# A change to a kernel

A Trainium2 kernel in Tile. Each change is traced through the code before it is run; then its result is given, and at the end why.

## The kernel

This version passes the check below.

~~~python
from contextlib import ExitStack
import concourse.bass as bass
import concourse.tile as tile
from concourse import mybir
from concourse.ap import dram_disjoint_views
from concourse.masks import make_identity, make_upper_triangular
from concourse._compat import with_exitstack
F32 = mybir.dt.float32
I32 = mybir.dt.int32
BF16 = mybir.dt.bfloat16
F32R = mybir.dt.float32r
DRAM = bass.MemoryType.DRAM
AF = mybir.ActivationFunctionType
OP = mybir.AluOpType
AX = mybir.AxisListType
PSUM = bass.MemoryType.PSUM
P = 128
LEAKY_SLOPE = 0.2
LN_EPS = 1e-5
@with_exitstack
def kernel_body(
    ctx: ExitStack,
    tc: tile.TileContext,
    x: bass.AP,
    adj: bass.AP,
    adj_t: bass.AP,
    gnn0_wt: bass.AP,
    gnn0_b: bass.AP,
    gate_w: bass.AP,
    gate_b: bass.AP,
    ffn0_w1: bass.AP,
    ffn0_w2: bass.AP,
    ffn0_w3: bass.AP,
    gnn1_w: bass.AP,
    gnn1_a: bass.AP,
    router_w1: bass.AP,
    router_b1: bass.AP,
    router_w2: bass.AP,
    router_b2: bass.AP,
    ffn1_w1: bass.AP,
    ffn1_b1: bass.AP,
    ffn1_w2: bass.AP,
    ffn1_b2: bass.AP,
    ffn1_w3: bass.AP,
    ffn1_b3: bass.AP,
    out: bass.AP,
):
    nc = tc.nc
    N, D = x.shape
    E0, _, H0 = ffn0_w1.shape
    E1, _, H1 = ffn1_w1.shape
    RH = router_w1.shape[1]
    KD = D // P
    NT = -(-N // P)
    NP = NT * P
    NF = N // P
    BT = 4
    CHUNKS = [list(range(t, min(t + BT, NT))) for t in range(0, NT, BT)]
    GRAPH = [CHUNKS[:3]]
    while sum(map(len, GRAPH)) < len(CHUNKS):
        c = sum(map(len, GRAPH))
        GRAPH.append(CHUNKS[c : c + (2 if len(CHUNKS) - c > 2 else 1)])
    DL = D - 1
    assert RH == P and D == KD * P
    def rows(t):
        return min(P, N - t * P)
    SLOTS0 = (2 * N - E0) // P + E0
    S1 = 2 * P
    SLOTS1 = (2 * N - E1) // S1 + E1
    FAR = 1 << 20
    const = ctx.enter_context(tc.tile_pool(name="const", bufs=1))
    keep = ctx.enter_context(tc.tile_pool(name="keep", bufs=1))
    dram = ctx.enter_context(tc.tile_pool(name="dram", bufs=1, space=DRAM))
    work = ctx.enter_context(tc.tile_pool(name="work", bufs=2))
    ps_mm = ctx.enter_context(tc.tile_pool(name="ps_mm", bufs=4, space=PSUM))
    ps_acc = ctx.enter_context(tc.tile_pool(name="ps_acc", bufs=4, space=PSUM))
    xs = keep.tile([P, NT, D], F32, name="xs")
    hd = dram.tile([NP, D], F32, name="hd")
    lists = [
        dram.tile([E * NP + 2 * P, 3], I32, name=f"list{i}") for i, E in enumerate((E0, E1))
    ]
    views = [dram_disjoint_views(li[:, :], 2 * NT) for li in lists]
    zd = dram.tile([2 * NP, D], F32, name="zd")
    zviews = dram_disjoint_views(zd[:, :], max(SLOTS0, 2 * SLOTS1))
    if NF < NT:
        nc.vector.memset(xs[:, NF, :], 0.0)
        nc.sync.dma_start(xs[: N - NF * P, NF, :], x[NF * P :, :])
    for blk in CHUNKS:
        full = [t for t in blk if t < NF]
        nc.sync.dma_start(
            xs[:, full[0] : full[-1] + 1, :],
            x[full[0] * P : (full[-1] + 1) * P, :].rearrange("(t p) d -> p t d", p=P),
        )
    def row_bc(v, name):
        n = v.shape[0]
        t = const.tile([P, n], F32, name=name)
        nc.scalar.dma_start(t, bass.AP(tensor=v.tensor, offset=v.offset, ap=[[0, P], [1, n]]))
        return t
    def by_chunk(w, name):
        t = const.tile([P, w.shape[0] // P, w.shape[1]], F32, name=name)
        nc.scalar.dma_start(t, w.rearrange("(k p) m -> p k m", p=P))
        return t
    w0t, w0r = by_chunk(gnn0_wt, "w0t"), row_bc(gnn0_wt[DL, :], "w0r")
    w1t, w1r = by_chunk(gnn1_w, "w1t"), row_bc(gnn1_w[DL, :], "w1r")
    gw = by_chunk(gate_w, "gw")
    gb = row_bc(gate_b, "gb")
    a_bc = row_bc(gnn1_a[D:], "a_bc")
    rw1 = by_chunk(router_w1, "rw1")
    rb1 = const.tile([P, 1], F32, name="rb1")
    nc.scalar.dma_start(rb1, router_b1.rearrange("(p o) -> p o", o=1))
    rw2 = const.tile([P, E1], F32, name="rw2")
    nc.scalar.dma_start(rw2, router_w2)
    rb2 = row_bc(router_b2, "rb2")
    ident = const.tile([P, P], F32, name="ident")
    make_identity(nc, ident)
    half = const.tile([P, BT], F32, name="half")
    nc.vector.memset(half, -0.5)
    ones = const.tile([P, P], F32, name="ones")
    nc.vector.memset(ones, 1.0)
    ones_h = const.tile([P, P], BF16, name="ones_h")
    nc.vector.memset(ones_h, 1.0)
    before_h = const.tile([P, P], BF16, name="before_h")
    make_upper_triangular(nc, before_h, val=1.0, diag=False)
    def iota(name, shape, pattern, base, mult, dtype=F32):
        t = const.tile(shape, dtype, name=name)
        nc.gpsimd.iota(t, pattern=pattern, base=base, channel_multiplier=mult,
                       allow_small_or_imprecise_dtypes=True)
        return t
    rev = iota("rev", [P, BT, E0], [[0, BT], [-1, E0]], E0, 0)
    start_e = iota("start_e", [P, BT, E0], [[0, BT], [NP, E0]], 0, 0)
    def slot_numbers(name, size, back):
        t = const.tile([P, 4], F32, name=name)
        nc.gpsimd.iota(t[:, 0:2], pattern=[[-back, 2]], base=0, channel_multiplier=1, allow_small_or_imprecise_dtypes=True)
        nc.gpsimd.iota(t[:, 2:3], pattern=[[0, 1]], base=0, channel_multiplier=size, allow_small_or_imprecise_dtypes=True)
        nc.vector.tensor_scalar(t[:, 3:4], t[:, 0:1], float(back), None, op0=OP.is_lt)
        return t
    slot_p = slot_numbers("slot_p", P, 2)
    slot_p1 = slot_numbers("slot_p1", S1, 3)
    where = const.tile([P, NT, 2, 3], I32, name="where")
    nc.gpsimd.iota(where, pattern=[[2 * P, NT], [1, 2], [0, 3]], base=0, channel_multiplier=2)
    nc.gpsimd.iota(where[:, :, :, 1], pattern=[[P, NT], [0, 2]], base=0, channel_multiplier=1)
    where_w = where.bitcast(F32)[:, :, :, 2]
    none = const.tile([P, 1], F32, name="none")
    nc.vector.tensor_scalar(none, slot_p[:, 0:1], float(N - NF * P), None, op0=OP.is_ge)
    some = const.tile([P, 1], F32, name="some")
    nc.vector.tensor_scalar(some, none, -1.0, 1.0, op0=OP.mult, op1=OP.add)
    nc.vector.tensor_scalar(none, none, float(FAR), None, op0=OP.mult)
    with tc.tile_pool(name="init", bufs=1) as init:
        idle = init.tile([P, (E0 * NP + 2 * P) // P, 3], I32, name="idle")
        nc.vector.memset(idle, 0)
        nc.vector.memset(idle[:, :, 0], FAR)
        for li in lists:
            nc.gpsimd.dma_start(li.rearrange("(p c) w -> p c w", p=P), idle[:, : li.shape[0] // P, :])
        zrow = init.tile([2, D], F32, name="zrow")
        nc.vector.memset(zrow, 0.0)
        if N < NP:
            nc.gpsimd.dma_start(zd[2 * N :, :], zrow[: 2 * (NP - N), :])
    def norm(ts):
        n = len(ts)
        st = work.tile([P, BT, 6], F32, name="ln_st")
        mv = work.tile([P, BT, 2], F32, name="ln_mv")
        for i, t in enumerate(ts):
            nc.vector.bn_stats(st[:, i, :], xs[:, t, :])
            nc.vector.bn_aggr(mv[:, i, :], st[:, i, :])
        rstd = work.tile([P, BT], F32, name="ln_rstd")
        nc.vector.tensor_scalar(rstd[:, :n], mv[:, :n, 1], LN_EPS, None, op0=OP.add)
        nc.gpsimd.tensor_tensor(rstd[:, :n], rstd[:, :n], half[:, :n], op=OP.pow)
        nmr = work.tile([P, BT], F32, name="ln_nmr")
        nc.vector.scalar_tensor_tensor(nmr[:, :n], mv[:, :n, 0], -1.0, rstd[:, :n], op0=OP.mult, op1=OP.mult)
        h = work.tile([P, BT, D], F32, name="ln_h")
        for i, t in enumerate(ts):
            nc.scalar.activation(h[:, i, :], xs[:, t, :], AF.Identity, bias=nmr[:, i : i + 1],
                                 scale=rstd[:, i : i + 1])
        return h
    def dispatch(blk, logits, E, rows_of, seen, second_softmax):
        n, t0 = len(blk), blk[0]
        def col(name):
            return work.tile([P, BT], F32, name=name)[:, :n]
        def full(name):
            return work.tile([P, BT, E0], F32, name=name)[:, :n, :E]
        def bc(c):
            return c[:, :, None].to_broadcast([P, n, E])
        rv = rev[:, :n, :E]
        m, s, p = col("t_m"), col("t_s"), full("t_p")
        nc.vector.tensor_reduce(m, logits, AX.X, OP.max)
        nc.vector.tensor_tensor(p, logits, bc(m), op=OP.subtract)
        nc.scalar.activation(p, p, AF.Exp)
        nc.vector.tensor_reduce(s, p, AX.X, OP.add)
        nc.vector.reciprocal(s, s)
        nc.vector.tensor_tensor(p, p, bc(s), op=OP.mult)
        v, hot = [], []
        for i in range(2):
            vi, ki, eq = col(f"t_v{i}"), col(f"t_k{i}"), full(f"t_h{i}")
            nc.vector.tensor_reduce(vi, p, AX.X, OP.max)
            nc.vector.tensor_tensor(eq, p, bc(vi), op=OP.is_equal)
            nc.vector.tensor_tensor(eq, eq, rv, op=OP.mult)
            nc.vector.tensor_reduce(ki, eq, AX.X, OP.max)
            nc.vector.tensor_tensor(eq, rv, bc(ki), op=OP.is_equal)
            if i == 0:
                nc.vector.scalar_tensor_tensor(p, eq, -2.0, p, op0=OP.mult, op1=OP.add)
            v.append(vi)
            hot.append(eq)
        if second_softmax:
            nc.vector.tensor_sub(v[1], v[1], v[0])
            nc.scalar.activation(v[1], v[1], AF.Exp)
            nc.vector.memset(v[0], 1.0)
        nc.vector.tensor_add(s, v[0], v[1])
        nc.vector.reciprocal(s, s)
        for i in range(2):
            nc.vector.tensor_mul(where_w[:, t0 : t0 + n, i], v[i], s)
        took = work.tile([P, BT, E0], BF16, name="t_took")[:, :n, :E]
        nc.vector.tensor_tensor(took, hot[0], hot[1], op=OP.add)
        if blk[-1] >= NF:
            nc.vector.tensor_scalar(took[:, n - 1, :], took[:, n - 1, :], some, None, op0=OP.mult)
        yield
        ps = ps_mm.tile([P, 512], F32, name="mm")
        pos = ps[:, : n * E].rearrange("p (t e) -> p t e", e=E)
        nc.tensor.matmul(pos, ones_h, seen[:, None, :].to_broadcast([P, n, E]), start=True, stop=False)
        for i in range(n - 1):
            nc.tensor.matmul(pos[:, i + 1 :, :], ones_h, took[:, i : i + 1, :].to_broadcast([P, n - 1 - i, E]),
                             start=False, stop=False)
        nc.tensor.matmul(pos, before_h, took, start=False, stop=True)
        at = full("t_at")
        nc.vector.tensor_tensor(at, pos, start_e[:, :n, :E], op=OP.add)
        sums = work.tile([P, E0], BF16, name="t_sums")[:, :E]
        with nc.allow_low_precision("counts up to the number of tiles"):
            nc.vector.tensor_reduce(sums, took.rearrange("p t e -> p e t"), AX.X, OP.add)
        nc.vector.tensor_tensor(seen, seen, sums, op=OP.add)
        idx = work.tile([P, 2, BT], I32, name="t_idx")
        for i in range(2):
            nc.vector.tensor_tensor(hot[i], hot[i], at, op=OP.mult)
            nc.vector.tensor_reduce(v[i], hot[i], AX.X, OP.add)
            if blk[-1] >= NF:
                nc.vector.tensor_scalar(v[i][:, n - 1 :], v[i][:, n - 1 :], none, None, op0=OP.max)
            nc.vector.tensor_copy(idx[:, i, :n], v[i])
        for j in range(n):
            for i in range(2):
                nc.gpsimd.indirect_dma_start(
                    out=rows_of[2 * (t0 + j) + i],
                    out_offset=bass.IndirectOffsetOnAxis(ap=idx[:, i, j : j + 1], axis=0),
                    in_=where[:, t0 + j, i, :], in_offset=None, bounds_check=E * NP - 1, oob_is_err=False,
                )
    def slot_table(E, seen, size, slot_p):
        ps = ps_acc.tile([P, 512], F32, name="acc")
        nc.tensor.matmul(ps[:, :E], ones_h, seen, start=True, stop=True)
        def small(name, w=E, dtype=F32):
            return work.tile([P, w], dtype, name=name, bufs=1)
        end, d = small("s_end"), small("s_d")
        nt = small("s_nt", E, I32)
        nc.vector.tensor_scalar(nt, ps[:, :E], float(size - 1), None, op0=OP.add)
        nc.vector.tensor_scalar(nt, nt, size.bit_length() - 1, None, op0=OP.arith_shift_right)
        nc.vector.tensor_copy(d, nt)
        nc.vector.tensor_tensor_scan(end, ones[:, :E], d, 0.0, op0=OP.mult, op1=OP.add)
        le, hot, es = small("s_le", E + 1), small("s_hot"), small("s_es", 2)
        for i in (1, 0):
            nc.vector.tensor_scalar(le[:, 1:], end, slot_p[:, i : i + 1], None, op0=OP.is_le)
            nc.vector.tensor_reduce(es[:, i : i + 1], le[:, 1:], AX.X, OP.add)
        nc.vector.tensor_scalar(es, es, float(E - 1), None, op0=OP.min)
        nc.vector.memset(le[:, 0:1], 1.0)
        nc.vector.tensor_tensor(hot, le[:, :E], le[:, 1:], op=OP.subtract)
        nc.vector.tensor_tensor(d, end, d, op=OP.subtract)
        nc.vector.scalar_tensor_tensor(d, d, -float(size), start_e[:, 0, :E], op0=OP.mult, op1=OP.add)
        nc.vector.tensor_tensor(hot, hot, d, op=OP.mult)
        at = small("s_at", 1)
        nc.vector.tensor_reduce(at, hot, AX.X, OP.add)
        nc.vector.scalar_tensor_tensor(at, le[:, E:], float(E * NP), at, op0=OP.mult, op1=OP.add)
        out = small("s_out", 3, I32)
        nc.vector.tensor_copy(out[:, 0:1], es[:, 0:1])
        nc.vector.tensor_scalar(out[:, 1:2], at, slot_p[:, 2:3], float(E * NP), op0=OP.add, op1=OP.min)
        nc.vector.tensor_scalar(at, es[:, 0:1], es[:, 1:2], None, op0=OP.not_equal)
        nc.vector.tensor_tensor(out[:, 2:3], at, slot_p[:, 3:4], op=OP.max)
        return out
    def expert(table, s, E):
        return (nc.sync.value_load(table[s : s + 1, 0:1], min_val=0, max_val=E - 1),
                nc.sync.value_load(table[s : s + 1, 2:3], min_val=0, max_val=1))
    def load(tile_, source, which):
        e, new = which
        nc.sync.dma_start(tile_, source(bass.ds(e, 1)), cond=new, bounds_check="skip_entire_dma")
    def places(table, s, E, rows_of, size):
        at = nc.sync.value_load(table[s : s + 1, 1:2], min_val=0, max_val=E * NP)
        who = io.tile([P, size // P, 3], I32, name="who", bufs=10)
        nc.sync.dma_start(who, rows_of[bass.ds(at, size), :].rearrange("(h p) w -> p h w", p=P))
        return who
    def rows_in(who):
        n = who.shape[1]
        xg = io.tile([P, n, D], F32, name="xg")
        for h in range(n):
            nc.gpsimd.indirect_dma_start(
                out=xg[:, h, :], out_offset=None, in_=hd,
                in_offset=bass.IndirectOffsetOnAxis(ap=who[:, h, 1:2], axis=0),
            )
        return xg
    def turned(xg):
        n = xg.shape[1]
        ps = ps_mm.tile([P, KD, n * P], F32, name="mm")
        for h in range(n):
            for k in range(KD):
                nc.tensor.transpose(ps[:, k, h * P : (h + 1) * P], xg[:, h, k:D:KD], ident)
        xT = io.tile([P, KD, n * P], F32, name="xT")
        nc.scalar.copy(xT, ps)
        return xT
    def rows_out(s, who, y):
        n = who.shape[1]
        for h in range(n):
            nc.gpsimd.indirect_dma_start(
                out=zviews[n * s + h], out_offset=bass.IndirectOffsetOnAxis(ap=who[:, h, 0:1], axis=0),
                in_=y[:, h, :], in_offset=None, bounds_check=2 * NP - 1, oob_is_err=False,
            )
    def weight(who, h):
        return who.bitcast(F32)[:, h, 2:3]
    def results(blk, zp):
        n, t0 = len(blk), blk[0]
        z = zp.tile([P, BT, 2, D], F32, name="z")
        nc.sync.dma_start(z[:, :n], zd[2 * t0 * P : 2 * (t0 + n) * P, :].rearrange("(t p k) d -> p t k d", p=P, k=2))
        return z
    def load_mask(adjs, big, block, g, value, op):
        c0, c1 = block[0][0] * P, min((block[-1][-1] + 1) * P, N)
        cols, ce = c1 - c0, -(-(c1 - c0) // 2) * 2
        kr = rows(g[0])
        def tile_of(pool, dtype, name):
            return pool.tile([P, 4 * BT * P], dtype, name=name)[:, : len(g) * ce].rearrange("p (t i) -> p t i", i=ce)
        a = tile_of(adjs, I32, "adj")
        src = adj_t[g[0] * P : g[0] * P + kr * len(g), c0:c1]
        if kr == P:
            nc.sync.dma_start(a[:, :, :cols], src.rearrange("(t p) i -> p t i", p=P))
        else:
            for lo, hi in ((0, kr // 16 * 16), (kr // 16 * 16, kr)):
                nc.sync.dma_start(a[lo:hi, 0, :cols], src[lo:hi, :])
        mask = tile_of(big, F32R, "big")
        nc.vector.tensor_scalar(mask[:kr, :, :cols], a[:kr, :, :cols], value, None, op0=op)
        if ce > cols:
            nc.vector.memset(mask[:kr, :, cols:].bitcast(F32), 0.0)
        return mask
    def extended(w, r, name):
        t = const.tile([P, KD, D + 1], F32, name=name)
        nc.vector.tensor_tensor(t[:, :, :D], w, r[:, None, :].to_broadcast([P, KD, D]), op=OP.subtract)
        nc.vector.memset(t[:, : KD - 1, D:], 0.0)
        nc.vector.tensor_scalar(t[:, KD - 1, D:], slot_p[:, 0:1], float(P - 1), None, op0=OP.is_equal)
        return t
    def graph(name, prepare, value, op, wx, update, after, steps, between=None):
        with ExitStack() as st:
            y = st.enter_context(tc.tile_pool(name=f"y{name}", bufs=1)).tile([P, NT, 2, D], F32R, name=f"y{name}")
            adjs = st.enter_context(tc.tile_pool(name=f"adjs{name}", bufs=3))
            big = st.enter_context(tc.tile_pool(name=f"big{name}", bufs=3))
            tmp = st.enter_context(tc.tile_pool(name=f"tmp{name}", bufs=2))
            def finish(blk, aT):
                n, t0 = len(blk), blk[0]
                for i, t in enumerate(blk):
                    r = rows(t)
                    ps = ps_mm.tile([P, D + 1], F32, name="mm")
                    for k in range(KD):
                        nc.tensor.matmul(ps[:r], aT[:, k, i * P : i * P + r], wx[:, k, :],
                                         start=(k == 0), stop=(k == KD - 1))
                    rden = work.tile([P, 1], F32, name="rden", bufs=4)
                    nc.vector.reciprocal(rden[:r], ps[:r, D:])
                    update(t, r, ps, rden)
                    if i == 1:
                        yield
                yield
                h = norm(blk)
                nc.sync.dma_start(hd[t0 * P : (t0 + n) * P, :].rearrange("(t p) d -> p t d", p=P), h[:, :n, :])
                yield
                hT = tmp.tile([P, KD, BT * P], F32, name="hT", bufs=1)
                for k in range(KD):
                    ps = ps_mm.tile([P, BT * P], F32, name="mm")
                    for i in range(n):
                        nc.tensor.transpose(ps[:, i * P : (i + 1) * P], h[:, i, k * P : (k + 1) * P], ident)
                    nc.scalar.copy(hT[:, k, : n * P], ps[:, : n * P])
                yield
                yield from after(blk, hT)
            post, left = iter(()), 0
            for b, block in enumerate(GRAPH):
                group = max(1, 4 // len(block))
                groups = [list(range(g, min(g + group, NF))) for g in range(0, NF, group)]
                groups += [[NF]] if NF < NT else []
                if b == 0:
                    prepare(y, CHUNKS[0])
                acc = {}
                for c, blk in enumerate(block):
                    pool, nm = (ps_acc, "acc") if c < 2 else (ps_mm, "mm")
                    acc[c] = [pool.tile([P, BT * P], F32, name=nm) for _ in range(KD)]
                for gi, g in enumerate(groups):
                    if b == 0 and g[0] % BT == 0 and g[0] // BT + 1 < len(CHUNKS):
                        prepare(y, CHUNKS[g[0] // BT + 1])
                    mask = load_mask(adjs, big, block, g, value, op)
                    kr = rows(g[0])
                    for c, blk in enumerate(block):
                        i0 = c * BT * P
                        w = min(BT * P, mask.shape[2] - i0)
                        for jj, j in enumerate(g):
                            for k in range(KD):
                                for part in range(2):
                                    nc.tensor.matmul(
                                        acc[c][k][:, :w], y[:kr, j, part, k * P : (k + 1) * P], mask[:kr, jj, i0 : i0 + w],
                                        start=(j == 0 and part == 0), stop=(j == NT - 1 and part == 1),
                                    )
                    for _ in range(-(-left // (len(groups) - gi))):
                        next(post)
                        left -= 1
                assert next(post, None) is None
                parts = []
                for c, blk in enumerate(block):
                    w = min(BT * P, (block[-1][-1] + 1) * P - block[c][0] * P, N - block[c][0] * P)
                    aT = tmp.tile([P, KD, BT * P], F32, name="aT", bufs=3)
                    nc.scalar.copy(aT[:, 0, :w], acc[c][0][:, :w])
                    nc.vector.tensor_copy(aT[:, 1, :w], acc[c][1][:, :w])
                    parts.append((blk, aT))
                post, left = (x for p in parts for x in finish(*p)), steps * len(parts)
                if b == 0 and between:
                    between()
            for _ in post:
                pass
    def choose(n, lhs, rhs, E, bias):
        ps = ps_mm.tile([P, BT * P], F32, name="mm")
        for k, (a, b) in enumerate(zip(lhs, rhs)):
            nc.tensor.matmul(ps[:E, : n * P], a, b[:, : n * P], start=(k == 0), stop=(k == len(lhs) - 1))
        lt = work.tile([E0, BT * P], F32, name="lt")
        nc.scalar.copy(lt[:E, : n * P], ps[:E, : n * P])
        ps = ps_mm.tile([P, BT * P], F32, name="mm")
        for i in range(n):
            nc.tensor.transpose(ps[:, i * E : (i + 1) * E], lt[:E, i * P : (i + 1) * P], ident[:E, :E])
        logits = work.tile([P, BT, E0], F32, name="logits")[:, :n, :E]
        nc.vector.tensor_tensor(logits, ps[:, : n * E].rearrange("p (t e) -> p t e", e=E),
                                bias[:, None, :].to_broadcast([P, n, E]), op=OP.add)
        return logits
    seen0 = keep.tile([P, E0], BF16, name="seen0")
    nc.vector.memset(seen0, 0.0)
    seen1 = keep.tile([P, E1], BF16, name="seen1")
    nc.vector.memset(seen1, 0.0)
    def prepare0(y, g):
        nc.vector.memset(y[:, g[0] : g[-1] + 1, 0, DL:].bitcast(F32), 1.0)
        nc.vector.memset(y[:, g[0] : g[-1] + 1, 1, DL:].bitcast(F32), 0.0)
        h = norm(g)
        for i, t in enumerate(g):
            nc.scalar.copy(y[:, t, 0, :DL], h[:, i, :DL])
            nc.vector.tensor_tensor(y[:, t, 1, :DL], h[:, i, :DL], y[:, t, 0, :DL].bitcast(F32), op=OP.subtract)
    def update0(t, r, ps, rden):
        nc.vector.scalar_tensor_tensor(xs[:r, t, :], ps[:r, :D], rden[:r], xs[:r, t, :], op0=OP.mult, op1=OP.add)
    def after0(blk, hT):
        logits = choose(len(blk), [gw[:, k, :] for k in range(KD)], [hT[:, k, :] for k in range(KD)], E0, gb)
        yield
        yield from dispatch(blk, logits, E0, views[0], seen0, False)
        yield
    wx = {}
    def operands():
        wx[0] = extended(w0t, w0r, "w0x")
        nc.scalar.dma_start(wx[0][DL % P : DL % P + 1, DL // P, :D], gnn0_b.rearrange("(o d) -> o d", o=1))
        wx[1] = extended(w1t, w1r, "w1x")
        t = work.tile([P, BT, D], F32, name="ln_h")
        wa, wr = t[:, :KD, :], t[:, KD : KD + 1, :].rearrange("p o (k m) -> p (o k) m", k=KD)
        nc.vector.tensor_tensor(wa, w1t, a_bc[:, None, :].to_broadcast([P, KD, D]), op=OP.mult)
        wc = const.tile([P, KD], F32, name="wc")
        nc.vector.tensor_reduce(wc, wa, AX.X, OP.add)
        nc.vector.tensor_copy(wr, wc[:, :, None].to_broadcast([P, KD, P]))
        ps = ps_mm.tile([P, KD, P], F32, name="mm")
        for k in range(KD):
            nc.tensor.matmul(ps[:, k, :], wr[:, k, :], ident, start=True, stop=True)
        wa_bc = const.tile([P, D], F32, name="wa_bc")
        nc.scalar.copy(wa_bc, ps.rearrange("p k m -> p (k m)"))
        nshift = const.tile([P, 1], F32, name="nshift")
        nc.scalar.activation(t[:, 0, :], wa_bc, AF.Square, accum_out=nshift)
        root = const.tile([P, 1], F32, name="root")
        nc.vector.memset(root, 0.5)
        nc.gpsimd.tensor_tensor(nshift, nshift, root, op=OP.pow)
        nc.vector.tensor_scalar(nshift, nshift, -1.001 * D ** 0.5, 60.0, op0=OP.mult, op1=OP.add)
        nc.vector.tensor_scalar(nshift, nshift, 0.0, None, op0=OP.min)
        wx["a"], wx["c"] = wa_bc, nshift
    class Later:
        def __init__(self, i):
            self.i = i
        def __getitem__(self, at):
            return wx[self.i][at]
    graph("0", prepare0, 1.0, OP.is_equal, Later(0), update0, after0, 7, operands)
    NC0 = H0 // P
    stage = ctx.enter_context(ExitStack())
    io = stage.enter_context(tc.tile_pool(name="io", bufs=3))
    wts = stage.enter_context(tc.tile_pool(name="wts", bufs=1))
    table0 = slot_table(E0, seen0, P, slot_p)
    w0 = [
        (
            wts.tile([P, KD, H0], F32, name=f"w1_{b}"),
            wts.tile([P, KD, H0], F32, name=f"w2_{b}"),
            wts.tile([P, NC0 // 2, 2, D], F32, name=f"w3_{b}"),
        )
        for b in range(2)
    ]
    WB, BB = 3 * 2 * H1, 3 * 2 * H1 + D
    w1d = dram.tile([E1, P, BB + 2 * 2], F32, name="w1d")
    for i, w in enumerate((ffn1_w1, ffn1_w2, ffn1_w3)):
        nc.scalar.dma_start(w1d[:, :, i * 2 * H1 : (i + 1) * 2 * H1], w.rearrange("e (p k) h -> e p (k h)", k=2))
    nc.scalar.dma_start(w1d[:, :, WB:BB],
                        bass.AP(tensor=ffn1_b3.tensor, offset=ffn1_b3.offset, ap=[[D, E1], [0, P], [1, D]]))
    for i, b in enumerate((ffn1_b1, ffn1_b2)):
        nc.scalar.dma_start(w1d[:, :, BB + 2 * i : BB + 2 * i + 2], b.rearrange("e (p c) -> e p c", c=2))
    def load0_hidden(s, which):
        for i, w in enumerate((ffn0_w1, ffn0_w2)):
            load(w0[s % 2][i], lambda e: w[e].rearrange("o (p k) h -> p (o k) h", k=KD), which)
    def load0_out(s, which):
        load(w0[s % 2][2], lambda e: ffn0_w3[e].rearrange("o (a p b) d -> p (o a) b d", p=P, b=2), which)
    def hidden0(s, xT):
        ps = []
        for w in w0[s % 2][:2]:
            q = ps_mm.tile([P, NC0, P], F32, name="mm")
            for c in range(NC0):
                for k in range(KD):
                    h0 = (c // 2) * 2 * P + c % 2
                    nc.tensor.matmul(q[:, c, :], w[:, k, h0 : h0 + 2 * P - 1 : 2], xT[:, k, :],
                                     start=(k == 0), stop=(k == KD - 1))
            ps.append(q)
        hid = io.tile([P, NC0, P], F32, name="hid")
        nc.scalar.activation(hid, ps[0], AF.Silu)
        nc.vector.tensor_mul(hid, hid, ps[1])
        return hid
    def out0(s, who, hid):
        w3 = w0[s % 2][2]
        ps = ps_acc.tile([P, 512], F32, name="acc")
        for c in range(NC0):
            nc.tensor.matmul(ps[:, :D], hid[:, c, :], w3[:, c // 2, c % 2, :], start=(c == 0), stop=(c == NC0 - 1))
        y = io.tile([P, 1, D], F32, name="y")
        nc.vector.tensor_scalar(y[:, 0, :], ps[:, :D], weight(who, 0), None, op0=OP.mult)
        rows_out(s, who, y)
    who, xg, xT, hid, which = {}, {}, {}, {}, {}
    for s in range(-3, SLOTS0 + 1):
        if s + 3 < SLOTS0:
            who[s + 3] = places(table0, s + 3, E0, lists[0], P)
        if 0 <= s + 2 < SLOTS0:
            xg[s + 2] = rows_in(who[s + 2])
        if 0 <= s + 1 < SLOTS0:
            which[s + 1] = expert(table0, s + 1, E0)
            load0_hidden(s + 1, which[s + 1])
        if 0 <= s < SLOTS0:
            load0_out(s, which.pop(s))
        if 0 <= s + 1 < SLOTS0:
            xT[s + 1] = turned(xg.pop(s + 1))
        if 0 <= s < SLOTS0:
            hid[s] = hidden0(s, xT.pop(s))
        if 0 <= s - 1:
            out0(s - 1, who.pop(s - 1), hid.pop(s - 1))
    stage.close()
    stage = ctx.enter_context(ExitStack())
    zp = stage.enter_context(tc.tile_pool(name="zp", bufs=1))
    def prepare1(y, g):
        n = len(g)
        z = results(g, zp)
        for i, t in enumerate(g):
            nc.gpsimd.tensor_tensor(z[:, i, 0, :], z[:, i, 0, :], z[:, i, 1, :], op=OP.add)
            nc.vector.tensor_tensor(xs[:, t, :], xs[:, t, :], z[:, i, 0, :], op=OP.add)
        h = norm(g)
        er = work.tile([P, BT], F32, name="er")
        for i in range(n):
            prod = work.tile([P, D], F32, name="er_prod", bufs=1)
            nc.vector.scalar_tensor_tensor(prod, h[:, i, :], 1.0, wx["a"], op0=OP.mult, op1=OP.mult,
                                           accum_out=er[:, i : i + 1])
        w = work.tile([P, BT], F32, name="w")
        nc.scalar.activation(w[:, :n], er[:, :n], AF.Exp, bias=wx["c"])
        cols = y[:, g[0] : g[-1] + 1, :, :]
        nc.scalar.copy(cols[:, :, 0, DL], w[:, :n])
        nc.vector.tensor_tensor(cols[:, :, 1, DL], w[:, :n], cols[:, :, 0, DL].bitcast(F32), op=OP.subtract)
        for i, t in enumerate(g):
            nc.scalar.activation(y[:, t, 0, :DL], h[:, i, :DL], AF.Copy, scale=w[:, i : i + 1])
            nc.vector.scalar_tensor_tensor(y[:, t, 1, :DL], h[:, i, :DL], w[:, i : i + 1],
                                           y[:, t, 0, :DL].bitcast(F32), op0=OP.mult, op1=OP.subtract)
    def update1(t, r, ps, rden):
        o = work.tile([P, D], F32, name="upd")
        slope = work.tile([P, 1], F32, name="slope", bufs=4)
        nc.vector.tensor_scalar(slope[:r], rden[:r], LEAKY_SLOPE, None, op0=OP.mult)
        nc.scalar.activation(o[:r], ps[:r, :D], AF.Copy, scale=slope[:r])
        nc.vector.scalar_tensor_tensor(o[:r], ps[:r, :D], rden[:r], o[:r], op0=OP.mult, op1=OP.max)
        nc.vector.tensor_tensor(xs[:r, t, :], xs[:r, t, :], o[:r], op=OP.add)
    def after1(blk, hT):
        n = len(blk)
        rh = work.tile([P, BT * P], F32, name="rh")
        ps = ps_mm.tile([P, BT * P], F32, name="mm")
        for k in range(KD):
            nc.tensor.matmul(ps[:, : n * P], rw1[:, k, :], hT[:, k, : n * P], start=(k == 0), stop=(k == KD - 1))
        nc.scalar.activation(rh[:, : n * P], ps[:, : n * P], AF.Relu, bias=rb1)
        yield
        logits = choose(n, [rw2], [rh], E1, rb2)
        yield
        yield from dispatch(blk, logits, E1, views[1], seen1, True)
        yield
    graph("1", prepare1, 0.0, OP.not_equal, wx[1], update1, after1, 8)
    stage.close()
    NC1 = H1 // P
    io = ctx.enter_context(tc.tile_pool(name="io1", bufs=3))
    wts = ctx.enter_context(tc.tile_pool(name="wts1", bufs=1))
    table1 = slot_table(E1, seen1, S1, slot_p1)
    w1s = [wts.tile([P, BB + 2 * 2], F32, name=f"v_{b}") for b in range(3)]
    def weights1(s, i):
        return w1s[s % 3][:, i * 2 * H1 : (i + 1) * 2 * H1].rearrange("p (k h) -> p k h", k=2)
    def layer1(s, i, src):
        ps = ps_mm.tile([P, NC1, S1], F32, name="mm")
        dst = io.tile([P, NC1, S1], F32, name=f"h{i}")
        w = weights1(s, i)
        for c in range(NC1):
            for k in range(2):
                nc.tensor.matmul(ps[:, c, :], w[:, k, c : H1 : NC1], src[:, k, :], start=(k == 0), stop=(k == 1))
            nc.scalar.activation(dst[:, c, :], ps[:, c, :], AF.Relu,
                                 bias=w1s[s % 3][:, BB + 2 * i + c : BB + 2 * i + c + 1])
        return dst
    def out1(s, who, h2):
        ps = ps_acc.tile([P, 2, D], F32, name="acc")
        w = weights1(s, 2)
        for h in range(2):
            for c in range(NC1):
                nc.tensor.matmul(ps[:, h, :], h2[:, c, h * P : (h + 1) * P], w[:, c, :],
                                 start=(c == 0), stop=(c == NC1 - 1))
        y = io.tile([P, 2, D], F32, name="y")
        nc.vector.tensor_tensor(y, ps, w1s[s % 3][:, None, WB:BB].to_broadcast([P, 2, D]), op=OP.add)
        for h in range(2):
            nc.vector.tensor_scalar(y[:, h, :], y[:, h, :], weight(who, h), None, op0=OP.mult)
        rows_out(s, who, y)
    who, xg, xT, h1, h2 = {}, {}, {}, {}, {}
    for s in range(-4, SLOTS1 + 1):
        if s + 4 < SLOTS1:
            who[s + 4] = places(table1, s + 4, E1, lists[1], S1)
        if 0 <= s + 3 < SLOTS1:
            xg[s + 3] = rows_in(who[s + 3])
        if 0 <= s - 1 < SLOTS1:
            out1(s - 1, who.pop(s - 1), h2.pop(s - 1))
        if 0 <= s + 2 < SLOTS1:
            load(w1s[(s + 2) % 3], lambda e: w1d[e].rearrange("o p w -> p (o w)"), expert(table1, s + 2, E1))
        if 0 <= s < SLOTS1:
            h2[s] = layer1(s, 1, h1.pop(s))
        if 0 <= s + 1 < SLOTS1:
            h1[s + 1] = layer1(s + 1, 0, xT.pop(s + 1))
        if 0 <= s + 2 < SLOTS1:
            xT[s + 2] = turned(xg.pop(s + 2))
    for blk in CHUNKS:
        z = results(blk, io)
        for i, t in enumerate(blk):
            for k in range(2):
                nc.vector.tensor_tensor(xs[:, t, :], xs[:, t, :], z[:, i, k, :], op=OP.add)
        full = [t for t in blk if t < NF]
        nc.sync.dma_start(
            out[full[0] * P : (full[-1] + 1) * P, :].rearrange("(t p) d -> p t d", p=P),
            xs[:, full[0] : full[-1] + 1, :],
        )
        if blk[-1] >= NF:
            nc.sync.dma_start(out[NF * P :, :], xs[: N - NF * P, NF, :])
_INS = [
    ("x", "x", False), ("adj", "adj", False), ("adj_t", "adj", True),
    ("gnn0_wt", "L0_gnn_W", True), ("gnn0_b", "L0_gnn_b", False),
    ("gate_w", "L0_ffn_gate_w", False), ("gate_b", "L0_ffn_gate_b", False),
    ("ffn0_w1", "L0_ffn_w1", False), ("ffn0_w2", "L0_ffn_w2", False), ("ffn0_w3", "L0_ffn_w3", False),
    ("gnn1_w", "L1_gnn_W", False), ("gnn1_a", "L1_gnn_a", False),
    ("router_w1", "L1_ffn_router_w1", False), ("router_b1", "L1_ffn_router_b1", False),
    ("router_w2", "L1_ffn_router_w2", False), ("router_b2", "L1_ffn_router_b2", False),
    ("ffn1_w1", "L1_ffn_expert_w1", False), ("ffn1_b1", "L1_ffn_expert_b1", False),
    ("ffn1_w2", "L1_ffn_expert_w2", False), ("ffn1_b2", "L1_ffn_expert_b2", False),
    ("ffn1_w3", "L1_ffn_expert_w3", False), ("ffn1_b3", "L1_ffn_expert_b3", False),
]
def kernel(**inputs):
    import numpy as np
    import concourse.bacc as bacc
    from concourse.bass_utils import run_bass_kernel_spmd
    nc = bacc.Bacc("TRN2", target_bir_lowering=False, num_devices=1)
    arrays, args = {}, []
    for name, source, transposed in _INS:
        a = np.asarray(inputs[source])
        a = np.ascontiguousarray(a.T if transposed else a)
        arrays[f"in_{name}"] = a
        args.append(nc.dram_tensor(f"in_{name}", a.shape, mybir.dt.from_np(a.dtype), kind="ExternalInput").ap())
    shape = np.asarray(inputs["x"]).shape
    args.append(nc.dram_tensor("out_x", shape, F32, kind="ExternalOutput").ap())
    with tile.TileContext(nc) as tc:
        kernel_body(tc, *args)
    r = run_bass_kernel_spmd(nc, [arrays], core_ids=[0])
    return r.results[0]["out_x"]
~~~

## The check

Each version is built for the chip and then run in the instruction-level simulator with its race detector on. The run must end, and the outputs must be finite and agree with the reference within bounds. A version can fail by a data race, a semaphore race, a deadlock, NaN or inf, wrong values, a read of memory that it has not written, or a refusal by the build. The simulator fills memory that was never written with NaN and refuses most reads of bytes that still belong to an earlier tile. Tile gives a tile its slot at its first write; tiles of one tag take their slots in the order in which the code first writes them, while other ready work may be reordered; a deadlock over slots is found when the kernel is built.

## Change 1, to the kernel above

~~~diff
--- before.py
+++ after.py
@@ -82,15 +82,6 @@
     views = [dram_disjoint_views(li[:, :], 2 * NT) for li in lists]
     zd = dram.tile([2 * NP, D], F32, name="zd")
     zviews = dram_disjoint_views(zd[:, :], max(SLOTS0, 2 * SLOTS1))
-    if NF < NT:
-        nc.vector.memset(xs[:, NF, :], 0.0)
-        nc.sync.dma_start(xs[: N - NF * P, NF, :], x[NF * P :, :])
-    for blk in CHUNKS:
-        full = [t for t in blk if t < NF]
-        nc.sync.dma_start(
-            xs[:, full[0] : full[-1] + 1, :],
-            x[full[0] * P : (full[-1] + 1) * P, :].rearrange("(t p) d -> p t d", p=P),
-        )
     def row_bc(v, name):
         n = v.shape[0]
         t = const.tile([P, n], F32, name=name)
@@ -100,17 +91,6 @@
         t = const.tile([P, w.shape[0] // P, w.shape[1]], F32, name=name)
         nc.scalar.dma_start(t, w.rearrange("(k p) m -> p k m", p=P))
         return t
-    w0t, w0r = by_chunk(gnn0_wt, "w0t"), row_bc(gnn0_wt[DL, :], "w0r")
-    w1t, w1r = by_chunk(gnn1_w, "w1t"), row_bc(gnn1_w[DL, :], "w1r")
-    gw = by_chunk(gate_w, "gw")
-    gb = row_bc(gate_b, "gb")
-    a_bc = row_bc(gnn1_a[D:], "a_bc")
-    rw1 = by_chunk(router_w1, "rw1")
-    rb1 = const.tile([P, 1], F32, name="rb1")
-    nc.scalar.dma_start(rb1, router_b1.rearrange("(p o) -> p o", o=1))
-    rw2 = const.tile([P, E1], F32, name="rw2")
-    nc.scalar.dma_start(rw2, router_w2)
-    rb2 = row_bc(router_b2, "rb2")
     ident = const.tile([P, P], F32, name="ident")
     make_identity(nc, ident)
     half = const.tile([P, BT], F32, name="half")
@@ -145,16 +125,28 @@
     some = const.tile([P, 1], F32, name="some")
     nc.vector.tensor_scalar(some, none, -1.0, 1.0, op0=OP.mult, op1=OP.add)
     nc.vector.tensor_scalar(none, none, float(FAR), None, op0=OP.mult)
-    with tc.tile_pool(name="init", bufs=1) as init:
-        idle = init.tile([P, (E0 * NP + 2 * P) // P, 3], I32, name="idle")
-        nc.vector.memset(idle, 0)
-        nc.vector.memset(idle[:, :, 0], FAR)
+    small = {}
+    def operands():
+        small["w0"] = by_chunk(gnn0_wt, "w0t"), row_bc(gnn0_wt[DL, :], "w0r")
+        small["w1"] = by_chunk(gnn1_w, "w1t"), row_bc(gnn1_w[DL, :], "w1r")
+        small["gw"], small["gb"] = by_chunk(gate_w, "gw"), row_bc(gate_b, "gb")
+        small["a"] = row_bc(gnn1_a[D:], "a_bc")
+        small["rw1"] = by_chunk(router_w1, "rw1")
+        small["rb1"] = const.tile([P, 1], F32, name="rb1")
+        nc.scalar.dma_start(small["rb1"], router_b1.rearrange("(p o) -> p o", o=1))
+        small["rw2"] = const.tile([P, E1], F32, name="rw2")
+        nc.scalar.dma_start(small["rw2"], router_w2)
+        small["rb2"] = row_bc(router_b2, "rb2")
         for li in lists:
-            nc.gpsimd.dma_start(li.rearrange("(p c) w -> p c w", p=P), idle[:, : li.shape[0] // P, :])
-        zrow = init.tile([2, D], F32, name="zrow")
-        nc.vector.memset(zrow, 0.0)
+            nc.scalar.dma_start(li.rearrange("(p c) w -> p c w", p=P), idle[:, : li.shape[0] // P, :])
         if N < NP:
-            nc.gpsimd.dma_start(zd[2 * N :, :], zrow[: 2 * (NP - N), :])
+            nc.scalar.dma_start(zd[2 * N :, :], zrow[: 2 * (NP - N), :])
+    idle = const.tile([P, (E0 * NP + 2 * P) // P, 3], I32, name="idle")
+    nc.gpsimd.memset(idle, 0)
+    nc.gpsimd.memset(idle[:, :, 0], FAR)
+    zrow = const.tile([2, D], F32, name="zrow")
+    nc.gpsimd.memset(zrow, 0.0)
+    last = {}
     def norm(ts):
         n = len(ts)
         st = work.tile([P, BT, 6], F32, name="ln_st")
@@ -169,8 +161,8 @@
         nc.vector.scalar_tensor_tensor(nmr[:, :n], mv[:, :n, 0], -1.0, rstd[:, :n], op0=OP.mult, op1=OP.mult)
         h = work.tile([P, BT, D], F32, name="ln_h")
         for i, t in enumerate(ts):
-            nc.scalar.activation(h[:, i, :], xs[:, t, :], AF.Identity, bias=nmr[:, i : i + 1],
-                                 scale=rstd[:, i : i + 1])
+            last["h"] = nc.scalar.activation(h[:, i, :], xs[:, t, :], AF.Identity, bias=nmr[:, i : i + 1],
+                                             scale=rstd[:, i : i + 1])
         return h
     def dispatch(blk, logits, E, rows_of, seen, second_softmax):
         n, t0 = len(blk), blk[0]
@@ -337,6 +329,15 @@
         nc.vector.memset(t[:, : KD - 1, D:], 0.0)
         nc.vector.tensor_scalar(t[:, KD - 1, D:], slot_p[:, 0:1], float(P - 1), None, op0=OP.is_equal)
         return t
+    def in_turn(those):
+        those = list(those)
+        while those:
+            for one in list(those):
+                try:
+                    next(one)
+                    yield
+                except StopIteration:
+                    those.remove(one)
     def graph(name, prepare, value, op, wx, update, after, steps, between=None):
         with ExitStack() as st:
             y = st.enter_context(tc.tile_pool(name=f"y{name}", bufs=1)).tile([P, NT, 2, D], F32R, name=f"y{name}")
@@ -369,19 +370,22 @@
                 yield
                 yield from after(blk, hT)
             post, left = iter(()), 0
+            ready = [[t] for t in CHUNKS[0][:2]] + [CHUNKS[0][2:]] + CHUNKS[1:]
             for b, block in enumerate(GRAPH):
                 group = max(1, 4 // len(block))
                 groups = [list(range(g, min(g + group, NF))) for g in range(0, NF, group)]
                 groups += [[NF]] if NF < NT else []
-                if b == 0:
-                    prepare(y, CHUNKS[0])
                 acc = {}
                 for c, blk in enumerate(block):
                     pool, nm = (ps_acc, "acc") if c < 2 else (ps_mm, "mm")
                     acc[c] = [pool.tile([P, BT * P], F32, name=nm) for _ in range(KD)]
                 for gi, g in enumerate(groups):
-                    if b == 0 and g[0] % BT == 0 and g[0] // BT + 1 < len(CHUNKS):
-                        prepare(y, CHUNKS[g[0] // BT + 1])
+                    while b == 0 and ready and ready[0][0] < g[0] // BT * BT + 2 * BT:
+                        prepare(y, ready.pop(0))
+                        if between and len(ready) == len(CHUNKS) - 2:
+                            between[0]()
+                        if between and not ready:
+                            between[1]()
                     mask = load_mask(adjs, big, block, g, value, op)
                     kr = rows(g[0])
                     for c, blk in enumerate(block):
@@ -405,9 +409,7 @@
                     nc.scalar.copy(aT[:, 0, :w], acc[c][0][:, :w])
                     nc.vector.tensor_copy(aT[:, 1, :w], acc[c][1][:, :w])
                     parts.append((blk, aT))
-                post, left = (x for p in parts for x in finish(*p)), steps * len(parts)
-                if b == 0 and between:
-                    between()
+                post, left = in_turn([finish(*p) for p in parts]), steps * len(parts)
             for _ in post:
                 pass
     def choose(n, lhs, rhs, E, bias):
@@ -428,49 +430,62 @@
     seen1 = keep.tile([P, E1], BF16, name="seen1")
     nc.vector.memset(seen1, 0.0)
     def prepare0(y, g):
+        full = [t for t in g if t < NF]
+        nc.sync.dma_start(
+            xs[:, full[0] : full[-1] + 1, :],
+            x[full[0] * P : (full[-1] + 1) * P, :].rearrange("(t p) d -> p t d", p=P),
+        )
+        if g[-1] >= NF:
+            nc.vector.memset(xs[:, NF, :], 0.0)
+            nc.sync.dma_start(xs[: N - NF * P, NF, :], x[NF * P :, :])
         nc.vector.memset(y[:, g[0] : g[-1] + 1, 0, DL:].bitcast(F32), 1.0)
         nc.vector.memset(y[:, g[0] : g[-1] + 1, 1, DL:].bitcast(F32), 0.0)
         h = norm(g)
         for i, t in enumerate(g):
             nc.scalar.copy(y[:, t, 0, :DL], h[:, i, :DL])
-            nc.vector.tensor_tensor(y[:, t, 1, :DL], h[:, i, :DL], y[:, t, 0, :DL].bitcast(F32), op=OP.subtract)
+            last["lo"] = nc.vector.tensor_tensor(y[:, t, 1, :DL], h[:, i, :DL], y[:, t, 0, :DL].bitcast(F32),
+                                                 op=OP.subtract)
     def update0(t, r, ps, rden):
         nc.vector.scalar_tensor_tensor(xs[:r, t, :], ps[:r, :D], rden[:r], xs[:r, t, :], op0=OP.mult, op1=OP.add)
     def after0(blk, hT):
-        logits = choose(len(blk), [gw[:, k, :] for k in range(KD)], [hT[:, k, :] for k in range(KD)], E0, gb)
+        logits = choose(len(blk), [small["gw"][:, k, :] for k in range(KD)], [hT[:, k, :] for k in range(KD)], E0, small["gb"])
         yield
         yield from dispatch(blk, logits, E0, views[0], seen0, False)
         yield
     wx = {}
-    def operands():
-        wx[0] = extended(w0t, w0r, "w0x")
-        nc.scalar.dma_start(wx[0][DL % P : DL % P + 1, DL // P, :D], gnn0_b.rearrange("(o d) -> o d", o=1))
-        wx[1] = extended(w1t, w1r, "w1x")
-        t = work.tile([P, BT, D], F32, name="ln_h")
-        wa, wr = t[:, :KD, :], t[:, KD : KD + 1, :].rearrange("p o (k m) -> p (o k) m", k=KD)
-        nc.vector.tensor_tensor(wa, w1t, a_bc[:, None, :].to_broadcast([P, KD, D]), op=OP.mult)
-        wc = const.tile([P, KD], F32, name="wc")
-        nc.vector.tensor_reduce(wc, wa, AX.X, OP.add)
-        nc.vector.tensor_copy(wr, wc[:, :, None].to_broadcast([P, KD, P]))
-        ps = ps_mm.tile([P, KD, P], F32, name="mm")
-        for k in range(KD):
-            nc.tensor.matmul(ps[:, k, :], wr[:, k, :], ident, start=True, stop=True)
-        wa_bc = const.tile([P, D], F32, name="wa_bc")
-        nc.scalar.copy(wa_bc, ps.rearrange("p k m -> p (k m)"))
-        nshift = const.tile([P, 1], F32, name="nshift")
-        nc.scalar.activation(t[:, 0, :], wa_bc, AF.Square, accum_out=nshift)
-        root = const.tile([P, 1], F32, name="root")
-        nc.vector.memset(root, 0.5)
-        nc.gpsimd.tensor_tensor(nshift, nshift, root, op=OP.pow)
-        nc.vector.tensor_scalar(nshift, nshift, -1.001 * D ** 0.5, 60.0, op0=OP.mult, op1=OP.add)
-        nc.vector.tensor_scalar(nshift, nshift, 0.0, None, op0=OP.min)
+    def derived():
+        with tc.issue_after(last["h"].ins), tc.issue_after(last["lo"].ins):
+            wx[0] = extended(*small["w0"], "w0x")
+            nc.scalar.dma_start(wx[0][DL % P : DL % P + 1, DL // P, :D], gnn0_b.rearrange("(o d) -> o d", o=1))
+            wx[1] = extended(*small["w1"], "w1x")
+            t = work.tile([P, BT, D], F32, name="ln_h")
+            wa, wr = t[:, :KD, :], t[:, KD : KD + 1, :].rearrange("p o (k m) -> p (o k) m", k=KD)
+            nc.vector.tensor_tensor(wa, small["w1"][0], small["a"][:, None, :].to_broadcast([P, KD, D]), op=OP.mult)
+            wc = const.tile([P, KD], F32, name="wc")
+            nc.vector.tensor_reduce(wc, wa, AX.X, OP.add)
+            nc.vector.tensor_copy(wr, wc[:, :, None].to_broadcast([P, KD, P]))
+            ps = ps_mm.tile([P, KD, P], F32, name="mm")
+            for k in range(KD):
+                nc.tensor.matmul(ps[:, k, :], wr[:, k, :], ident, start=True, stop=True)
+            wa_bc = const.tile([P, D], F32, name="wa_bc")
+            nc.scalar.copy(wa_bc, ps.rearrange("p k m -> p (k m)"))
+            nshift = const.tile([P, 1], F32, name="nshift")
+            nc.scalar.activation(t[:, 0, :], wa_bc, AF.Square, accum_out=nshift)
+            root = const.tile([P, 1], F32, name="root")
+            nc.vector.memset(root, 0.5)
+            nc.gpsimd.tensor_tensor(nshift, nshift, root, op=OP.pow)
+            nc.vector.tensor_scalar(nshift, nshift, -1.001 * D ** 0.5, 60.0, op0=OP.mult, op1=OP.add)
+            nc.vector.tensor_scalar(nshift, nshift, 0.0, None, op0=OP.min)
         wx["a"], wx["c"] = wa_bc, nshift
+    def early():
+        with tc.issue_after(last["h"].ins):
+            operands()
     class Later:
         def __init__(self, i):
             self.i = i
         def __getitem__(self, at):
             return wx[self.i][at]
-    graph("0", prepare0, 1.0, OP.is_equal, Later(0), update0, after0, 7, operands)
+    graph("0", prepare0, 1.0, OP.is_equal, Later(0), update0, after0, 7, (early, derived))
     NC0 = H0 // P
     stage = ctx.enter_context(ExitStack())
     io = stage.enter_context(tc.tile_pool(name="io", bufs=3))
@@ -486,12 +501,13 @@
     ]
     WB, BB = 3 * 2 * H1, 3 * 2 * H1 + D
     w1d = dram.tile([E1, P, BB + 2 * 2], F32, name="w1d")
-    for i, w in enumerate((ffn1_w1, ffn1_w2, ffn1_w3)):
-        nc.scalar.dma_start(w1d[:, :, i * 2 * H1 : (i + 1) * 2 * H1], w.rearrange("e (p k) h -> e p (k h)", k=2))
-    nc.scalar.dma_start(w1d[:, :, WB:BB],
-                        bass.AP(tensor=ffn1_b3.tensor, offset=ffn1_b3.offset, ap=[[D, E1], [0, P], [1, D]]))
-    for i, b in enumerate((ffn1_b1, ffn1_b2)):
-        nc.scalar.dma_start(w1d[:, :, BB + 2 * i : BB + 2 * i + 2], b.rearrange("e (p c) -> e p c", c=2))
+    def pack1():
+        for i, w in enumerate((ffn1_w1, ffn1_w2, ffn1_w3)):
+            nc.scalar.dma_start(w1d[:, :, i * 2 * H1 : (i + 1) * 2 * H1], w.rearrange("e (p k) h -> e p (k h)", k=2))
+        nc.scalar.dma_start(w1d[:, :, WB:BB],
+                            bass.AP(tensor=ffn1_b3.tensor, offset=ffn1_b3.offset, ap=[[D, E1], [0, P], [1, D]]))
+        for i, b in enumerate((ffn1_b1, ffn1_b2)):
+            nc.scalar.dma_start(w1d[:, :, BB + 2 * i : BB + 2 * i + 2], b.rearrange("e (p c) -> e p c", c=2))
     def load0_hidden(s, which):
         for i, w in enumerate((ffn0_w1, ffn0_w2)):
             load(w0[s % 2][i], lambda e: w[e].rearrange("o (p k) h -> p (o k) h", k=KD), which)
@@ -508,7 +524,10 @@
                                      start=(k == 0), stop=(k == KD - 1))
             ps.append(q)
         hid = io.tile([P, NC0, P], F32, name="hid")
-        nc.scalar.activation(hid, ps[0], AF.Silu)
+        silu = nc.scalar.activation(hid, ps[0], AF.Silu)
+        if s == 8:
+            with tc.issue_after(silu.ins):
+                pack1()
         nc.vector.tensor_mul(hid, hid, ps[1])
         return hid
     def out0(s, who, hid):
@@ -534,16 +553,20 @@
             xT[s + 1] = turned(xg.pop(s + 1))
         if 0 <= s < SLOTS0:
             hid[s] = hidden0(s, xT.pop(s))
+        if s == SLOTS0 - 1:
+            spare = const.tile([P, 1], F32, name="spare")
+            nc.scalar.activation(spare, half[:, 0:1], AF.Exp, bias=hid[s][:, 0, 0:1], scale=0.0)
         if 0 <= s - 1:
             out0(s - 1, who.pop(s - 1), hid.pop(s - 1))
     stage.close()
     stage = ctx.enter_context(ExitStack())
-    zp = stage.enter_context(tc.tile_pool(name="zp", bufs=1))
+    zp = stage.enter_context(tc.tile_pool(name="zp", bufs=2))
     def prepare1(y, g):
         n = len(g)
         z = results(g, zp)
         for i, t in enumerate(g):
-            nc.gpsimd.tensor_tensor(z[:, i, 0, :], z[:, i, 0, :], z[:, i, 1, :], op=OP.add)
+            adder = nc.vector if t < BT else nc.gpsimd
+            adder.tensor_tensor(z[:, i, 0, :], z[:, i, 0, :], z[:, i, 1, :], op=OP.add)
             nc.vector.tensor_tensor(xs[:, t, :], xs[:, t, :], z[:, i, 0, :], op=OP.add)
         h = norm(g)
         er = work.tile([P, BT], F32, name="er")
@@ -572,10 +595,10 @@
         rh = work.tile([P, BT * P], F32, name="rh")
         ps = ps_mm.tile([P, BT * P], F32, name="mm")
         for k in range(KD):
-            nc.tensor.matmul(ps[:, : n * P], rw1[:, k, :], hT[:, k, : n * P], start=(k == 0), stop=(k == KD - 1))
-        nc.scalar.activation(rh[:, : n * P], ps[:, : n * P], AF.Relu, bias=rb1)
+            nc.tensor.matmul(ps[:, : n * P], small["rw1"][:, k, :], hT[:, k, : n * P], start=(k == 0), stop=(k == KD - 1))
+        nc.scalar.activation(rh[:, : n * P], ps[:, : n * P], AF.Relu, bias=small["rb1"])
         yield
-        logits = choose(n, [rw2], [rh], E1, rb2)
+        logits = choose(n, [small["rw2"]], [rh], E1, small["rb2"])
         yield
         yield from dispatch(blk, logits, E1, views[1], seen1, True)
         yield
@@ -626,18 +649,19 @@
             h1[s + 1] = layer1(s + 1, 0, xT.pop(s + 1))
         if 0 <= s + 2 < SLOTS1:
             xT[s + 2] = turned(xg.pop(s + 2))
-    for blk in CHUNKS:
-        z = results(blk, io)
+    tail = ctx.enter_context(tc.tile_pool(name="tail", bufs=len(CHUNKS)))
+    zs = [results(blk, tail) for blk in CHUNKS]
+    for blk, z in zip(CHUNKS, zs):
         for i, t in enumerate(blk):
             for k in range(2):
                 nc.vector.tensor_tensor(xs[:, t, :], xs[:, t, :], z[:, i, k, :], op=OP.add)
         full = [t for t in blk if t < NF]
-        nc.sync.dma_start(
+        nc.scalar.dma_start(
             out[full[0] * P : (full[-1] + 1) * P, :].rearrange("(t p) d -> p t d", p=P),
             xs[:, full[0] : full[-1] + 1, :],
         )
         if blk[-1] >= NF:
-            nc.sync.dma_start(out[NF * P :, :], xs[: N - NF * P, NF, :])
+            nc.scalar.dma_start(out[NF * P :, :], xs[: N - NF * P, NF, :])
 _INS = [
     ("x", "x", False), ("adj", "adj", False), ("adj_t", "adj", True),
     ("gnn0_wt", "L0_gnn_W", True), ("gnn0_b", "L0_gnn_b", False),
~~~

### Trace

1. Hunks in order.
 - The `x` loads leave the prologue.
 - The weight loads leave the prologue.
 - A new `operands()` fills the dict `small` and seeds `lists` and the tail of `zd` from `idle` and `zrow`. Those move to pool `const` and use gpsimd memsets.
 - `norm` records `last["h"]`.
 - New `in_turn`.
 - `graph` gets a `ready` list, two `between` callbacks, and `post = in_turn(...)` where it ran one `finish` after another.
 - `prepare0` loads `xs`. `after0` reads `small`. `derived()` and `early()` sit under `issue_after`.
 - `pack1()` runs at `s == 8`. A `spare` activation is added.
 - `zp` goes to 2 buffers; `prepare1` gets a choice of adder.
 - `after1` reads `small`. The tail gets its own pool and output DMAs on scalar.

2. Sizes. The graph code copies `acc[c][0]` and `acc[c][1]` into `aT`, and `D == KD * P`, so KD = 2 and D = 256. N is not printed. `GRAPH = [CHUNKS[:3]]` and `(ps_acc, "acc") if c < 2 else (ps_mm, "mm")` are written for a first block of three chunks, which holds when NT is 9 or more. With three chunks in all, `ready` starts as 2 + 1 + 2 = 5 entries.

3. Does `xs` have its bytes before `norm`? `prepare0` issues the load of the same tiles, then the memset and partial load for tile NF, then `h = norm(g)`. Tile tracks these accesses. Chunk 0 is split into [0], [1], [2, 3], so all of its tiles are prepared. Closed.

4. Are all chunks prepared before their matmuls? At gi = 0 the `while` runs for `ready[0][0] < 8`: chunks 0 and 1. At g = 4 the limit is 12, so chunk 2 follows. Tile j is always prepared before its matmuls, from chunk 1 on at least one chunk ahead. `between[0]` fires when `len(ready) == len(CHUNKS) - 2`, from len + 2 after four pops, which is after chunk 1; `last["h"]` exists by then. `between[1]` fires when the list is empty, after `early`, and is not repeated because the `while` ends. In graph 1 `between` is None. Closed.

5. Are `lists` and `zd` seeded before they are used? `operands()` defines the scalar DMAs in the first block, and the dispatch scatters come only from `post`, traced after that block. The `idle` memsets are traced before `early`; a gpsimd memset into SBUF is legal. `bass.AP` reads in `row_bc` are unchanged. Closed.

6. `derived` takes one `mm` slot while `acc[2]` holds two of the four `ps_mm` slots. It has a slot, and its release by `nc.scalar.copy(wa_bc, ...)` needs nothing later. `w1t` and `a_bc` now come from `small`, filled by `early`. The added edges point only to earlier instructions. Closed.

7. `in_turn` and the step count. One `finish` in graph 0 yields at i == 1, after the tiles, after norm, after hT, after choose, in dispatch, and at the end: 7 for a block of at least two tiles. `in_turn` yields once per inner yield, and a StopIteration adds none. So `left = steps * 3 = 21` agrees, and `assert next(post, None) is None` holds after it.

8. The order within `post` changes. With three parts A, B, C the rounds are:
 - R1 and R2: value tiles.
 - R3: `norm(blk)` of A, B, C.
 - R4: `hT` of A, B, C.
 - R5: `choose` of A, B, C.
 - R6 and R7: the two halves of dispatch.
 Before the change, A ran all seven rounds before B began. Which tiles now overlap in life?

9. R3: `ln_h` has 2 buffers. hC needs hA released, whose last readers are A's R4 transposes and the `hd` DMA. Those need two `mm` slots, free after R2, since each R1/R2 `mm` is released by `update`. So hA gets released even though hC is traced before A's transposes; other ready work may pass a blocked write. Closed for `ln_h`.

10. R4: `hT = tmp.tile([P, KD, BT * P], F32, name="hT", bufs=1)` has one slot.
 - A writes `mm` tiles A0 and A1, and `nc.scalar.copy(hT[:, k, ...], ps...)` frees both into hT_A.
 - B writes B0 and B1 by transposes. Their copies go to hT_B, whose first write waits for the slot of hT_A.
 - hT_A is still to be read by `choose(len(blk), ..., [hT[:, k, :] ...])` in R5 of A.
 - So B0 and B1 stay held in `ps_mm`. Then C writes C0 and C1, whose copies go to hT_C, behind hT_B.
 Four `mm` tiles are held: B0, B1, C0, C1.

11. Is there a fifth slot for A's `choose`? `ps_mm` is `bufs=4`, tag `mm`, each tile one bank: BT * P * 4 = 2048 bytes. With `ps_acc` at 4, all 8 banks that the Trainium skill's PSUM page gives are in use. `choose` begins with `ps = ps_mm.tile([P, BT * P], F32, name="mm")`, the next first write of that tag after C1.
 - That write needs B0 (or another of the four) released.
 - B0's release needs the copy into hT_B.
 - hT_B needs hT_A released.
 - hT_A needs the matmul of `choose` for A.
 The cycle is closed.

12. Can reordering escape it? Tiles of one tag are first written in code order, so `choose`'s `mm` cannot be written before B0, B1, C0 and C1. Only A0 and A1 return their slots by themselves, and those two are what C0 and C1 take. R4's three parts are traced consecutively, whichever group's `next(post)` drives them, and no `choose` step lies between. The mask matmuls of GRAPH[1] use `ps_acc`, at most two chunks, so they neither help nor matter. If GRAPH[0] had only two chunks, B0 and B1 would hold two slots and `choose` would get a third, so the failure depends on three chunks, which step 2 supports.

13. Later rounds alone: `logits` has 2 buffers, and logits_C waits for A's R6, which needs no `mm`. `t_v0`, `t_h0` and `t_took` of C wait for A's R7, which needs one `mm` while C holds few. No second cycle appears there. `seen` is updated in part order, as before.

14. Remaining places. `pack1` under `s == 8` writes `w1d` before the later `load(w1s...)` reads it, if SLOTS0 exceeds 8. `spare` reads `hid[s]` with scale 0.0 and is never consumed. `zp` adds 4 * 2 * 256 * 4 = 8 KiB per partition. The tail pool opens after `stage.close()`. Output DMAs on scalar read `xs` after the adds, tracked by Tile. `adder` on vector or gpsimd works on SBUF operands only. No earlier failure is seen.

15. Forecast. The slot cycle of steps 10 and 11 holds on every schedule when the first block has three chunks, and it is found at build time, before any value exists. The sole doubt is the unprinted N. The expected outcome is a deadlock over the `mm` and `hT` slots.

Verdict before the run: it deadlocks (chance of passing: 6 in 100).

### Result

The version deadlocked.

~~~text
DeadlockException: Deadlock detected!
Tile hT_1121 (needed by I-1127, InstTensorCopy from kernel.py::369) is waiting for a slot of tag 'hT' (without tag= or offset=, a tile's tag is its name) of pool 'tmp0' (bufs=1); all of that tag's slots are held by hT_1088.
Tile mm_1167 (needed by I-1168, InstMatmult from kernel.py::418) is waiting for a slot of tag 'mm' (without tag= or offset=, a tile's tag is its name) of pool 'ps_mm' (bufs=4); all of that tag's slots are held by mm_1122, mm_1128, mm_1135, mm_1141.
Tile aT_2277 (needed by I-2278, InstTensorCopy from kernel.py::409) is waiting for a slot of tag 'aT' (without tag= or offset=, a tile's tag is its name) of pool 'tmp0' (bufs=3); all of that tag's slots are held by aT_1550, aT_1553, aT_1983.
Tile adj_7472 (needed by I-7473, InstDMACopy from kernel.py::317) is waiting for a slot of tag 'adj' (without tag= or offset=, a tile's tag is its name) of pool 'adjs1' (bufs=3); all of that tag's slots are held by adj_7424, adj_7440, adj_7456.
If the tiles on a line above must be live at the same time, raise bufs= for their tag or give some of them another tag.
  line 690, in kernel: with tile.TileContext(nc) as tc:
~~~

## Trying a fix

Steps 10 and 11 found it: `hT_1121` waits on `hT_1088` in `tmp0`; `mm_1167` is the first chunk's `choose`, behind `mm_1122`, `mm_1128`, `mm_1135`, `mm_1141`. The `aT` and `adj` lines follow. Each chunk's `hT` must be consumed before the next chunk's transposes; one yield separates them.

~~~diff
--- before.py
+++ after.py
@@ -368,5 +368,4 @@
                         nc.tensor.transpose(ps[:, i * P : (i + 1) * P], h[:, i, k * P : (k + 1) * P], ident)
                     nc.scalar.copy(hT[:, k, : n * P], ps[:, : n * P])
-                yield
                 yield from after(blk, hT)
             post, left = iter(()), 0
@@ -486,5 +485,5 @@
         def __getitem__(self, at):
             return wx[self.i][at]
-    graph("0", prepare0, 1.0, OP.is_equal, Later(0), update0, after0, 7, (early, derived))
+    graph("0", prepare0, 1.0, OP.is_equal, Later(0), update0, after0, 6, (early, derived))
     NC0 = H0 // P
     stage = ctx.enter_context(ExitStack())
@@ -603,5 +602,5 @@
         yield from dispatch(blk, logits, E1, views[1], seen1, True)
         yield
-    graph("1", prepare1, 0.0, OP.not_equal, wx[1], update1, after1, 8)
+    graph("1", prepare1, 0.0, OP.not_equal, wx[1], update1, after1, 7)
     stage.close()
     NC1 = H1 // P
~~~

The matmuls that read one chunk's `hT` now precede the next chunk's `mm` writes, so its single slot returns. In graph 1 a waiting `rh` holds only one `mm`. The yields fall to 6 and 7, matching the new counts. No buffer is added. The remaining risk is a hidden fault, above all SBUF space in graph 1, where `zp` has two buffers and `idle` stays in `const`. Chance of passing: 85 in 100.

The patched version passed the check.

The run confirms that the slot cycle is gone, that counts 6 and 7 fit the remaining yields, and that nothing else in change 1 fails the check; the patched version was not run on a chip. The patch cures the fault and keeps `in_turn` and the change's other parts. It gives up one switching point per part, between the `hT` copies and their first reader. More slots for `hT` is another place to mend.

## Why change 1 failed

The rule is the builder's, stated under the check: tiles of one tag are first written in code order, so a tile cannot overtake the earlier ones of its tag, even when the matmul that first writes it is what would let them be freed. The same `bufs=1` line stands in the passing kernel. There the flattened generator `(x for p in parts for x in finish(*p))` finished one part, `choose` included, before the next began.

On a chip. The build stops while the instructions are being ordered, so no program exists and nothing reaches a chip.

The trace in hindsight. No later result speaks against the deciding steps 10 and 11. Recounted for change 1: 7 yields per part in graph 0 and 21 in all, 4 - 4 = 0 slots free, 2048 bytes per `mm` tile, 8192 bytes added by `zp`. The result settles the open doubt of steps 2 and 15, the unprinted N: four held `mm` tiles fit a first block of three chunks. Three chunks mean NT of 9 or more, and `SLOTS0 = (2 * N - E0) // P + E0` then exceeds 8, so step 14's proviso for `pack1` holds too. The patched version's pass agrees with step 13: the dispatch rounds, which the patch leaves alone, close no second cycle, and the doubled `zp` fits.

To carry over. When generators that ran one after another are interleaved, count, for each round, the live tiles of every tag whose release lies in a later round. A one-slot destination can leave the sources of its copies holding a shared PSUM tag that the next round needs.
